# A change to a kernel

A Trainium2 kernel in raw Bass. Each change is traced through the code before it is run; then its result is given, and at the end why.

## The inputs

From the reference program:

~~~python
kernel_name = 'mk_xattn_ffn_d1_seqx_r4_a0ad05'
~~~

The reference program's inputs, by name, type and shape:

~~~text
x: float32 [4, 1024, 256]
ctx_1024: float32 [4, 77, 256]
L0_xattn_Wq: float32 [256, 256]
L0_xattn_Wkv: float32 [256, 512]
L0_xattn_Wout: float32 [256, 256]
L0_xattn_bout: float32 [256]
L0_ffn_w_fc: float32 [1024, 256]
L0_ffn_b_fc: float32 [1024]
L0_ffn_w_proj: float32 [256, 1024]
L0_ffn_b_proj: float32 [256]
~~~

## The kernel

This version passes the check below. Parts that the changes do not touch are left out, as marked.

~~~python
from contextlib import ExitStack
import concourse.bass as bass
from concourse import mybir
F32 = mybir.dt.float32
BF16 = mybir.dt.bfloat16
U32 = mybir.dt.uint32
I32 = mybir.dt.int32
ACT = mybir.ActivationFunctionType
ALU = mybir.AluOpType
AXX = mybir.AxisListType.X
P = 128
B, N, D = 4, 1024, 256
CTX = 77
HEADS, DH = 16, 16
HID = 4 * D
# ... lines 16 to 18 left out
TT = N // P
KT = -(-(CTX + N) // P)
KEYS = KT * P
KD = D // P
KH = HID // P
GH = 4
GROUPS = HEADS // GH
CHUNK = 512
CHUNKS = N // CHUNK
SUB = CHUNK // P
# ... lines 29 to 31 left out
GUARD = SLOTS * DH
ROWS = GUARD + 3
# ... lines 34 to 38 left out
VW = DH + 1
def chunk_steps():
    steps = []
    for c in range(CHUNKS):
        segs = []
        for t in range(KT):
            first = max(c * CHUNK, P * t - CTX) if t else c * CHUNK
            if first < (c + 1) * CHUNK:
                segs.append((t, first, (c + 1) * CHUNK - first))
        while segs:
            t, first, n = segs.pop(0)
            step = [(t, first, n, 0)]
            for s in segs:
                if n + s[2] <= CHUNK and n < CHUNK:
                    step.append((*s, n))
                    segs.remove(s)
                    break
            steps.append((c, step))
    return steps
# ... lines 58 to 78 stand in the diff
        for d, item in ((2, ("hamax", 2 * p)), (3, ("hq", 2 * p)), (4, ("hamax", 2 * p + 1)), (5, ("hq", 2 * p + 1)),
# ... lines 80 to 91 stand in the diff
        at[14 + 2 * t].append(("v", t))
# ... lines 93 to 100 stand in the diff
            at[12 + 16 * i + 2 * n].append(("wT", 4 * i + n))
    for g in range(GROUPS):
        for c in range(CHUNKS):
            s = NS * g + CHUNK_LAST[c] + 2
# ... lines 105 to 123 stand in the diff
    for s in SECTIONS:
        items = [it for k in range(SLOT_N) for it in slot_items(s, k) if it[0] in IN_BANK]
        used = [0] * NBANK
        for n, it in enumerate(items):
            where[s, it] = (n % NBANK, used[n % NBANK])
            used[n % NBANK] += 1
        base[s], step[s] = list(total), used
        total = [a + REPEAT.get(s, 1) * u for a, u in zip(total, used)]
    return where, base, step
BANK_AT, BANK_BASE, BANK_STEP = bank_counts()
class Where:
    def __init__(self, section, att=None, it=0):
        self.section, self.it = section, it
# ... lines 137 to 142 stand in the diff
            self.section == "pro" and used == 0
def build(nc, x, ctx_in, Wq, Wkv, Wout, bout, w_fc, b_fc, w_proj, b_proj, out):
    with ExitStack() as ctx:
        def sb(name, shape, dt=F32):
            return ctx.enter_context(nc.sbuf_tensor(name, shape, dt))
        def sem(name):
            return ctx.enter_context(nc.semaphore(name))
        ident = sb("ident", [P, P])
        ident_b = sb("ident_b", [P, P], BF16)
        mask = sb("mask", [P, P], BF16)
# ... lines 153 to 157 left out
        wq = sb("wq", [P, KD, D])
        wk = sb("wk", [P, KD, D])
        wv = sb("wv", [P, KD, D])
# ... lines 161 to 163 left out
        x_in = sb("x_in", [P, TT, D])
        ctx_rows = sb("ctx_rows", [CTX, D])
# ... lines 166 to 169 left out
        q_stack = sb("q_stack", [P, 2, GH, N], BF16)
# ... lines 171 to 173 left out
        probs = sb("probs", [P, 2, GH, CHUNK])
        o_rows = sb("o_rows", [P, 2, CHUNK])
        o_rec = sb("o_rec", [P, SUB * GH])
        att = sb("att", [P, TT, D])
        attT = sb("attT", [P, 2, KD, P])
# ... lines 179 to 182 left out
        xqT = sb("xqT", [P, 2, KD, P], BF16)
        hid = sb("hid", [P, 2, HID])
        hq = sb("hq", [P, 2, HID], BF16)
        hT = sb("hT", [P, 2, KH, P], BF16)
# ... lines 187 to 190 left out
        squares = sb("squares", [P, 2, CHUNK], BF16)
# ... lines 192 to 195 left out
        over = sb("over", [2 * GH, KD], BF16)
# ... lines 197 to 202 left out
        var = sb("var", [P, SUB])
        rs = sb("rs", [P, SUB])
        rt = sb("rt", [P, SUB])
        amax = sb("amax", [P, 2048 // BLK])
        magic = sb("magic", [P, 2048 // BLK])
        psS = ctx.enter_context(nc.psum_tensor("psS", [P, 4, CHUNK], F32))
        psO = ctx.enter_context(nc.psum_tensor("psO", [P, CHUNK], F32))
        psD = [ctx.enter_context(nc.psum_tensor(f"psD{i}", [P, CHUNK], F32)) for i in range(NBANK)]
        w_loaded = sem("w_loaded")
        w_taken = sem("w_taken")
        consts = sem("consts")
        pool_set = sem("pool_set")
        presets = sem("presets")
        bfc_parts = sem("bfc_parts")
        bfc_placed = sem("bfc_placed")
        dve_w = sem("dve_w")
        x_loaded = sem("x_loaded")
        ctx_loaded = sem("ctx_loaded")
        xres_loaded = sem("xres_loaded")
# ... lines 222 to 228 stand in the diff
        dve_o = sem("dve_o")
        dve_g = sem("dve_g")
        xn_ready = sem("xn_ready")
        pool_mid = sem("pool_mid")
        parts_ready = sem("parts_ready")
        v_copied = sem("v_copied")
        stacked = [sem("stacked0"), sem("stacked1")]
        lead_ready = sem("lead_ready")
        mid_ready = sem("mid_ready")
        squared = sem("squared")
# ... lines 239 to 242 left out
        fcw_loaded = sem("fcw_loaded")
        biases_loaded = sem("biases_loaded")
        bfc_loaded = sem("bfc_loaded")
        guard_scored = sem("guard_scored")
        guard_read = sem("guard_read")
# ... lines 248 to 253 stand in the diff
        o_copied = sem("o_copied")
        att_ready = sem("att_ready")
        x1_ready = sem("x1_ready")
        x1_read = sem("x1_read")
        x1_biased = sem("x1_biased")
# ... lines 259 to 264 stand in the diff
        bfc_rest = x_res[0:3, SUB:TT, :].rearrange("p a b -> p (a b)")
        bias_parts = [xq[0:3, :, :].rearrange("p a b -> p (a b)")] + \
            [hT[0:3, i, :, :].rearrange("p a b -> p (a b)") for i in range(2)]
        block = ctx.enter_context(nc.Block())
        def taken(w, item):
            n, used, _ = w.bank(item)
            return bank_free[n], used + 1
        def read_flag(eng, b):
            eng.wait_ge(flag_ready, b + 1)
            eng.sem_inc(flag_seen, 1)
            return eng.value_load(flag_i[0:1, 0:1], min_val=0, max_val=2 * GH) > 0
        def sections(eng, emit):
# ... lines 277 to 280 left out
            emit(Where("last", B - 1))
            emit(Where("epi"))
        @block.sync
        def _(sp):
            def load(dst, src, s):
                sp.dma_start(dst, src).then_inc(s, 16)
# ... lines 287 to 296 stand in the diff
                load(bfc_rows, b_fc.rearrange("(a d) -> a d", a=1).to_broadcast([3, HID]), bfc_loaded)
                load(wo[:, :, :], Wout.rearrange("(k p) n -> p k n", p=P), biases_loaded)
                load(bout_all[:, :], bout.rearrange("(a d) -> a d", a=1).to_broadcast([P, D]), biases_loaded)
                load(bproj_all[:, :], b_proj.rearrange("(a d) -> a d", a=1).to_broadcast([P, D]), biases_loaded)
            def stack(b, g):
                buf, hf, lo = g % 2, g // 2, 64 * (g % 2)
                sp.wait_ge(parts_ready, b * UNITS + 5 * (hf + 1))
                if not (isinstance(b, int) and b == 0 and g < 2):
                    sp.wait_ge(pair_scored, (b * GROUPS + g - 1) * 2 * NS)
                for s in range(SLOTS):
                    sp.dma_start(q_stack[DH * s:DH * (s + 1), buf, :, :],
                                 q_parts[lo:lo + 64, hf, Q_PART[s], :]).then_inc(stacked[buf], 16)
                    sp.dma_start(k_stack[DH * s:DH * (s + 1), buf, :, :],
                                 k_parts[lo:lo + 64, hf, K_PART[s], :]).then_inc(stacked[buf], 16)
            def place_guard(b, g, guarded):
                with sp.If(guarded):
                    sp.wait_ge(guard_split, (b * GROUPS + g + 1) * 4)
# ... lines 314 to 316 left out
                with sp.Else():
                    sp.sem_inc(guard_placed, 48)
            def emit(w):
                a = w.att
                stages = SECTIONS[w.section]
                if "att" in stages:
                    guarded = read_flag(sp, a)
                    place_guard(a, 0, guarded)
                    if "prep" in stages:
                        sp.wait_ge(parts_ready, UNITS * (a + 1))
                        for c in range(2):
                            load(x_in[:, SUB * c:SUB * (c + 1), :],
                                 x[w.prep].rearrange("(c t p) d -> c p t d", p=P, c=2)[c], x_loaded)
                        load(ctx_rows[:, :], ctx_in[w.prep], ctx_loaded)
                    stack(a, 1)
                    if "weights" in stages:
                        late_loads()
                for k in range(SLOT_N):
                    if "att" in stages and k % NS == NS - 1 and k // NS < GROUPS - 1:
                        place_guard(a, k // NS + 1, guarded)
                    if "att" in stages and k in (NS, 2 * NS):
# ... lines 338 to 340 left out
                    for item in slot_items(w.section, k):
# ... lines 342 to 354 left out
                        if kind == "proj":
                            sp.wait_ge(*taken(w, item))
# ... lines 357 to 361 left out
            for s in y_stored:
                sp.wait_ge(s, 16 * (B * TT // 4 + 1))
        @block.gpsimd
        def _(pool):
            pool.memset(ident[:, :], 0.0).then_inc(pool_mid, 1)
            pool.memset(mask[:, :], 0.0).then_inc(pool_mid, 1)
            pool.wait_ge(pool_mid, 2)
            pool.affine_select(out=ident[:, :], in_=ident[:, :], compare_op=ALU.not_equal, fill=1.0, base=0,
                               pattern=[[-1, P]], channel_multiplier=1).then_inc(pool_mid, 1)
            pool.affine_select(out=mask[:, :], in_=mask[:, :], compare_op=ALU.is_ge, fill=HIDDEN_SCORE, base=0,
                               pattern=[[1, P]], channel_multiplier=-1).then_inc(consts, 1)
            pool.memset(zero[:, :], 0.0).then_inc(consts, 1)
            pool.wait_ge(pool_mid, 3)
            pool.tensor_copy(ident_b[:, :], ident[:, :]).then_inc(consts, 1)
            pool.wait_ge(consts, 3)
            pool.memset(v_aug[:, :, :, DH:VW], 1.0).then_inc(pool_set, 1)
            pool.wait_ge(pool_set, 1)
            pool.memset(k_stack[GUARD:ROWS, :, :, :], 1.0).then_inc(pool_set, 1)
            pool.wait_ge(pool_set, 2)
            pool.memset(q_stack[GUARD:ROWS, :, :, :].bitcast(F32), 0.0).then_inc(pool_set, 1)
# ... lines 382 to 387 stand in the diff
                            pool.wait_ge(biases_loaded, 16 * 3)
                            for t in range(TT):
# ... lines 390 to 405 stand in the diff
                                pool.wait_ge(pv_done, w.att * SLOT_N + NS * (n + 1))
                            pool.tensor_tensor(v_aug[:, :, GH * n:GH * (n + 1), 0:DH],
                                               v_new[:, :, DH * GH * n:DH * GH * (n + 1)]
                                               .rearrange("p t (h d) -> p t h d", d=DH),
# ... lines 410 to 423 stand in the diff
                def exp(k, pair):
                    act.wait_ge(pair_scored, a * 2 * SLOT_N + 2 * k + pair + 1)
                    if k >= 2 or not isinstance(a, int) or a > 0:
                        act.wait_ge(pv_done, a * SLOT_N + k - 1)
                    n = sum(s[2] for s in STEPS[k % NS][1])
                    act.activation(probs[:, k % 2, 2 * pair:2 * pair + 2, 0:n], psS[:, 2 * pair:2 * pair + 2, 0:n],
                                   ACT.Exp, scale=DH ** -0.5).then_inc(probs_ready, 1)
                def copy_o(b, gc):
                    act.wait_ge(pv_done, b * SLOT_N + NS * (gc // CHUNKS) + CHUNK_LAST[gc % CHUNKS] + 1)
                    if gc >= 2 or not isinstance(b, int) or b > 0:
                        act.wait_ge(att_ready, b * GROUPS * CHUNKS + gc - 1)
                    act.copy(o_rows[:, gc % 2, :], psO[:, :]).then_inc(o_copied, 1)
                def read_out(item):
                    kind, t = item
                    n, used, _ = w.bank(item)
# ... lines 439 to 441 left out
                    if kind == "ctxT":
                        last = act.copy(xcT[:, :, 0:CTX], halves[:, :, 0:CTX])
                    if kind == "xnT":
                        last = act.copy(xcT[:, :, CTX + P * t:CTX + P * (t + 1)], halves)
                    if kind == "v":
                        if t == 0 and w.section != "pro":
# ... lines 448 to 454 stand in the diff
                        if t >= 2:
                            act.wait_ge(*taken(w, ("proj", t - 2)))
                        last = act.copy(hT[:, t % 2, :, :].rearrange("p k n -> p (k n)"), ps[:, :].bitcast(BF16))
# ... lines 458 to 464 stand in the diff
                        for s in stacked:
                            act.wait_ge(s, 16 * 2 * SLOTS * (2 * a + hf + 1))
                    act.wait_ge(bank_full[n], used + 1)
                    act.copy(parts[:, hf, 0, lo:hi], psD[n][:, 0:hi - lo]).then_inc(lead_ready, 1)
                    act.wait_ge(*taken(w, item))
                    act.copy(parts[:, hf, 1, lo:hi], rest[:, t % 2, 0:hi - lo]).then_inc(mid_ready, 1)
                if "att" in stages:
                    if w.section == "first":
                        act.wait_ge(presets, 2)
                    exp(0, 0)
                    exp(0, 1)
                if "ffn" in stages:
                    copy_o(w.ffn, GROUPS * CHUNKS - 1)
                for k in range(SLOT_N):
                    attends = "att" in stages and k + 1 < SLOT_N
# ... lines 480 to 485 stand in the diff
                            leading_parts(item)
                        if item[0] == "fc":
                            t, half = item[1] // 2, item[1] % 2
                            n, used, _ = w.bank(item)
                            act.wait_ge(bank_full[n], used + 1)
                            if t >= 2:
                                act.wait_ge(hq_ready, TT * w.ffn + t - 1)
# ... lines 493 to 500 left out
        def _(dve):
            def chain(s, ins, count):
                ins.then_inc(s, 1)
                dve.wait_ge(s, count)
            def layer_norm(src, dst, s, c0):
                for t in range(SUB):
                    last = dve.bn_stats(stats[:, t, :], src[:, t, :])
# ... lines 508 to 527 left out
                for t in range(SUB):
                    last = dve.tensor_scalar(dst[:, t, :], src[:, t, :], mean[:, t:t + 1], rs[:, t:t + 1],
# ... lines 530 to 543 left out
                return dve.tensor_tensor(q.rearrange("p (a k) -> p a k", k=BLK), vb, mb, ALU.subtract)
            def quantise(v, q, n, s, c0):
                exponents(v, n, s, c0)
                return round_off(v, q, n, s, c0)
            dve.memset(xcT[:, :, CTX + N:KEYS], 0.0)
            dve.memset(ones3[:, :], 1.0)
# ... lines 550 to 565 stand in the diff
                                  ident[:, :].rearrange("p (g d h) -> p g h d", g=2, d=DH), AXX,
                                  ALU.add).then_inc(presets, 1)
            def emit(w):
                a = w.att
                stages = SECTIONS[w.section]
                def guard(g):
                    G = a * GROUPS + g
                    with dve.If(guarded):
                        for j in range(GH):
                            for qt in range(TT):
                                dve.wait_ge(guard_scored, G * GH * TT + j * TT + qt + 1)
# ... lines 577 to 587 left out
                    with dve.Else():
                        dve.sem_inc(guard_read, GH * TT)
                        dve.sem_inc(guard_split, 4)
                def handle(item):
                    kind, t = item
                    if kind in IN_BANK and kind not in BY_ACT and kind != "fc":
                        n, used, _ = w.bank(item)
                        ps = psD[n]
                        dve.wait_ge(bank_full[n], used + 1)
                        def evac(ins, ready=None):
                            ins.then_inc(bank_free[n], 1)
                            if ready is not None:
                                dve.wait_ge(bank_free[n], used + 1)
                                dve.sem_inc(ready, 1)
                    if kind == "ln1":
                        dve.wait_ge(x_loaded, 16 * (2 * w.prep + 1 + t) if w.section == "pro" else
                                    16 * 2 * (w.prep + 1))
# ... lines 605 to 611 stand in the diff
                        dve.wait_ge(lead_ready, w.prep * UNITS + t + 1)
# ... lines 613 to 619 stand in the diff
                        c0 = 4 * w.prep
                        dve.wait_ge(*taken(w, ("norm", UNITS - 1)))
                        dve.tensor_reduce(norm_q[:, :], norms[:, :, 0:2], AXX, ALU.max)
                        chain(dve_b, dve.tensor_reduce(norm_k[:, :], norms[:, :, 2:5], AXX, ALU.max), c0 + 1)
                        chain(dve_b, dve.tensor_tensor(norm_q[:, :], norm_q[:, :], norm_k[:, :], ALU.mult), c0 + 2)
                        dve.tensor_scalar(over[:, :], norm_q[:, :], SAFE_SQ, None, ALU.is_gt).then_inc(over_ready, 1)
                    if kind == "flag":
                        c0 = 4 * w.prep + 2
                        chain(dve_b, dve.tensor_reduce(flag_new[:, :], ps[0:1, 0:KD], AXX, ALU.max), c0 + 1)
                        chain(dve_b, dve.tensor_tensor(flag_f[:, :], flag_f[:, :], flag_new[:, :], ALU.max), c0 + 2)
                        dve.sem_inc(bank_free[n], 1)
# ... lines 631 to 649 left out
                    if kind in ("oT", "oTl"):
                        b, t = (a, t) if kind == "oT" else (w.ffn, GROUPS * CHUNKS - 1)
                        g, c = t // CHUNKS, t % CHUNKS
                        rows = ps[:, :].rearrange("p (a b) -> p a b", b=32)
                        dve.reciprocal(o_rec[:, :], rows[:, :, DH]).then_inc(dve_o, 1)
                        dve.wait_ge(dve_o, b * GROUPS * CHUNKS + t + 1)
                        rec = o_rec[:, :].rearrange("p (s j) -> p s j", s=SUB)
                        dst = att[:, SUB * c:SUB * (c + 1), 64 * g:64 * (g + 1)]
                        evac(dve.tensor_tensor(dst.rearrange("p s (j d) -> p s j d", d=DH),
# ... lines 659 to 674 stand in the diff
                        evac(dve.tensor_copy(xqT[:, t % 2, :, :].rearrange("p k n -> p (k n)"),
                                             ps[:, 0:P].bitcast(BF16)))
                    if kind == "hamax":
                        dve.wait_ge(*taken(w, ("fc", 2 * t)))
                        dve.wait_ge(*taken(w, ("fc", 2 * t + 1)))
                        exponents(hid[:, t % 2, :], HID, dve_hq, 4 * (TT * w.ffn + t))
                    if kind == "hq":
                        round_off(hid[:, t % 2, :], hq[:, t % 2, :], HID, dve_hq,
                                  4 * (TT * w.ffn + t)).then_inc(hq_ready, 1)
                    if kind == "proj":
                        dve.wait_ge(x1_biased, 2 * w.ffn + t // SUB + 1)
                        dve.wait_ge(y_stored[t % 4], 16 * (TT // 4 * w.ffn + t // 4 + 1))
# ... lines 687 to 689 left out
                    guard(0)
                for k in range(SLOT_N):
                    if "att" in stages and k % NS == NS - 1 and k // NS < GROUPS - 1:
                        guard(k // NS + 1)
                    for item in slot_items(w.section, k):
                        handle(item)
# ... lines 696 to 705 stand in the diff
                def handle(item):
                    kind, t = item
                    if kind not in IN_BANK:
                        return
                    n, used, fresh = w.bank(item)
                    ps = psD[n]
                    if not fresh:
                        pe.wait_ge(bank_free[n], used)
                    if kind == "ctxT":
                        pe.wait_ge(ctx_loaded, 16 * (w.prep + 1))
                        for kk in range(KD):
                            last = pe.transpose(ps[:, kk * P:kk * P + CTX], ctx_rows[:, kk * P:(kk + 1) * P],
                                                ident[0:CTX, 0:CTX])
                    if kind == "xnT":
                        pe.wait_ge(xn_ready, 2 * w.prep + t // SUB + 1)
# ... lines 721 to 740 stand in the diff
                    if kind == "flag":
                        pe.wait_ge(over_ready, w.prep + 1)
                        last = pe.matmul(ps[:, 0:KD], ones8[:, :], over[:, :], start=True, stop=True)
                    if kind == "wT":
                        i = t % 4
                        pe.wait_ge(w_taken, t // 4 + 1)
                        for kk in range(2):
                            for h in range(2):
                                src = (2 * i + h) * D + kk * P if t < 4 else h * HID + (2 * i + kk) * P
                                last = pe.transpose(ps[:, 64 * (2 * kk + h):64 * (2 * kk + h + 1)].bitcast(BF16),
                                                    w_quant[:, src:src + P], ident_b[:, :])
                    if kind in ("oT", "oTl"):
                        b, t = (a, t) if kind == "oT" else (w.ffn, GROUPS * CHUNKS - 1)
                        pe.wait_ge(o_copied, b * GROUPS * CHUNKS + t + 1)
                        for s in range(SUB):
                            last = pe.transpose(ps[:, s * P:(s + 1) * P], o_rows[:, t % 2, s * P:(s + 1) * P],
# ... lines 757 to 766 stand in the diff
                                             start=(kk == 0), stop=(kk == KD - 1))
                    if kind == "xqT":
                        pe.wait_ge(xq_ready, 2 * w.ffn + t // SUB + 1)
                        for kk in range(KD):
                            last = pe.transpose(ps[:, kk * P // 2:(kk + 1) * P // 2].bitcast(BF16),
                                                xq[:, t % SUB, kk * P:(kk + 1) * P], ident_b[:, :])
                    if kind == "fc":
                        tt, half = t // 2, t % 2
                        cols = slice(512 * half, 512 * (half + 1))
                        pe.wait_ge(*taken(w, ("xqT", tt)))
                        if w.section == "loop" and item == ("fc", 0):
                            pe.wait_ge(bfc_placed, 48)
                        pe.matmul(ps[:, :], ones3[:, :], bfc3[:, cols], start=True, stop=False)
                        for kk in range(KD):
                            last = pe.matmul(ps[:, :], xqT[:, tt % 2, kk, :], wfc[:, kk, cols],
                                             start=False, stop=(kk == KD - 1))
                    if kind == "hT":
                        pe.wait_ge(hq_ready, TT * w.ffn + t + 1)
                        for kk in range(KH):
                            last = pe.transpose(ps[:, kk * P // 2:(kk + 1) * P // 2].bitcast(BF16),
                                                hq[:, t % 2, kk * P:(kk + 1) * P], ident_b[:, :])
                    if kind == "proj":
                        pe.wait_ge(*taken(w, ("hT", t)))
                        for kk in range(KH):
                            last = pe.matmul(ps[:, 0:D], hT[:, t % 2, kk, :], wproj[:, kk, :],
                                             start=(kk == 0), stop=(kk == KH - 1))
                    last.then_inc(bank_full[n], 1)
                def guard(g):
# ... lines 795 to 797 left out
                    with pe.If(guarded):
                        if g or w.section != "first":
                            pe.wait_ge(probs_ready, a * 2 * SLOT_N + 2 * NS * g)
                        for j in range(GH):
                            for qt in range(TT):
                                if j or qt:
                                    pe.wait_ge(guard_read, G * GH * TT + j * TT + qt)
                                keys = CTX + P * (qt + 1)
                                for bank in range(-(-keys // 512)):
                                    lo, hi = 512 * bank, min(512 * (bank + 1), keys)
                                    m0 = max(lo, keys - P)
                                    last = pe.matmul(psS[:, bank, 0:hi - lo],
                                                     q_stack[0:GUARD, buf, j, P * qt:P * (qt + 1)],
                                                     k_stack[0:GUARD, buf, j, lo:hi], start=True, stop=(m0 >= hi))
                                    if m0 < hi:
                                        last = pe.matmul(psS[:, bank, m0 - lo:hi - lo], mask[:, :],
                                                         ident_b[:, m0 - keys + P:hi - keys + P],
                                                         start=False, stop=True)
                                last.then_inc(guard_scored, 1)
                        pe.wait_ge(guard_read, (G + 1) * GH * TT)
                        for qt in range(TT):
                            last = pe.transpose(psS[0:GH, 2 + qt // 4, P * (qt % 4):P * (qt % 4 + 1)],
                                                neg_max[:, qt, :], ident[:, :])
                        last.then_inc(guard_T, 1)
                        pe.wait_ge(guard_placed, 48 * (G + 1))
                    with pe.Else():
                        pe.sem_inc(guard_scored, GH * TT)
                        pe.sem_inc(guard_T, 1)
                def pv(k):
# ... lines 827 to 833 stand in the diff
                        gc = CHUNKS * g + c
                        if gc or w.section != "first":
                            pe.wait_ge(o_copied, a * GROUPS * CHUNKS + gc)
                    for s, (t, first, n, off) in enumerate(segs):
                        for j in range(GH):
                            h = GH * g + j
                            last = pe.matmul(psO[32 * j:32 * j + VW, first - c * CHUNK:first - c * CHUNK + n],
# ... lines 841 to 844 left out
                    last.then_inc(pv_done, 1)
                def score_pair(k, pair):
                    g, (c, segs) = k // NS, STEPS[k % NS]
                    buf = g % 2
                    if k:
# ... lines 850 to 865 stand in the diff
                for k in range(SLOT_N):
                    if "att" in stages and k + 1 < SLOT_N:
                        if (k + 1) % NS == 0:
                            guard((k + 1) // NS)
                        score_pair(k + 1, 0)
# ... lines 871 to 880 left out
def kernel(**inputs):
# ... lines 882 to 887 left out
    for name in _INS:
        a = _np.ascontiguousarray(inputs[name])
        arrays[f"in_{name}_dram"] = a
        args.append(nc.dram_tensor(f"in_{name}_dram", a.shape, _mybir.dt.from_np(a.dtype), kind="ExternalInput").ap())
    shape, dtype = _OUT
    args.append(nc.dram_tensor("out_0_dram", shape, _mybir.dt.from_np(_np.dtype(dtype)), kind="ExternalOutput").ap())
# ... lines 894 to 896 left out
~~~

## The check

Each version is built for the chip and then run in the instruction-level simulator with its race detector on. The run must end, and the outputs must be finite and agree with the reference within bounds. A version can fail by a data race, a semaphore race, a deadlock, NaN or inf, wrong values, a read of memory that it has not written, or a refusal by the build. The simulator fills memory that was never written with NaN and refuses most reads of bytes that still belong to an earlier tile. The race detector takes semaphore waits and drains, with what follows from them, as order. Queue order serves between TensorE's matmuls and transposes, except in the row-tile case below; on another engine it does not order a compute instruction's write after an earlier compute instruction's read, whatever the distance. It also counts as data races, when nothing orders them, two engines on one PSUM bank and 32-partition quadrant, reads included; two matmuls from different row tiles of one tiling mode into one bank and quadrant; and two Pool instructions in which different Q7 cores both read or both write the same 16 partitions, the cores being counted from each operand's start partition. A wait on an engine's compute instruction covers its earlier compute instructions. Most reads of SBUF or PSUM bytes last written under another tensor's name are refused, padding included.

## Change 1, to the kernel above

~~~diff
--- before.py
+++ after.py
@@ -58,21 +58,23 @@
 STEPS = chunk_steps()
 NS = len(STEPS)
 SLOT_N = GROUPS * NS
+def diagonal(seg):
+    t, first, n, _ = seg
+    return max(min(P * t - CTX + P, first + n) - first, 0)
+CUT_STEPS = [sum(any(diagonal(s) for s in segs) for _, segs in STEPS[:i]) for i in range(NS + 1)]
 CHUNK_LAST = [max(i for i, (c, _) in enumerate(STEPS) if c == cc) for cc in range(CHUNKS)]
 UNITS = 10
+PIECE = (0, 2, 1, 3, 4)
 K_COLS = [(0, 512), (512, 1024), (1024, KEYS)]
 def plan():
     at = [[] for _ in range(SLOT_N)]
-    at[1].append(("oTl", 0))
-    for t in range(TT):
-        s = t if t < SUB else t + 1
-        at[s].append(("attT", t))
-        at[s + 1].append(("wout", t))
-    for c, s in enumerate((5, 21)):
-        at[s].append(("ln2", c))
-        at[s + 2].append(("q2", c))
-    for p in range(TT // 2):
-        s = 9 + 10 * p
+    at[0].append(("oTl", 0))
+    for i in range(SUB):
+        at[1 + i].append(("attT", SUB + i))
+        at[2 + i].append(("wout", SUB + i))
+    at[7].append(("ln2", 1))
+    at[18].append(("q2", 1))
+    for p, s in enumerate((3, 14, 25, 35)):
         for t in (2 * p, 2 * p + 1):
             at[s].append(("xqT", t))
             at[s + 1] += [("fc", 2 * t), ("fc", 2 * t + 1)]
@@ -80,12 +82,17 @@
                         (5, ("hT", 2 * p)), (6, ("proj", 2 * p)), (7, ("hT", 2 * p + 1)), (8, ("proj", 2 * p + 1))):
             at[s + d].append(item)
     at[14].append(("xres", 0))
+    for i in range(SUB):
+        at[42 + i // 2].append(("attT", i))
+        at[43 + i // 2].append(("wout", i))
+    at[45].append(("ln2", 0))
+    at[47].append(("q2", 0))
     at[3].append(("ctxT", 0))
-    at[2].append(("ln1", 0))
-    at[6].append(("ln1", 1))
+    at[1].append(("ln1", 0))
+    at[5].append(("ln1", 1))
     for t in range(TT):
         at[4 + t if t < SUB else 5 + t].append(("xnT", t))
-    for n, s in enumerate((13, 15, 17, 20, 22, 28, 30, 32, 35, 37)):
+    for n, s in enumerate((13, 15, 17, 19, 21, 27, 29, 31, 33, 36)):
         at[s].append(("qk", n))
         at[s + 3].append(("norm", n))
     for t in range(KT):
@@ -93,8 +100,8 @@
     at[32] += [("vcopy", 0), ("vcopy", 1)]
     at[37].append(("vcopy", 2))
     at[SLOT_N - 1].append(("vcopy", 3))
-    at[41].append(("over", 0))
-    at[43].append(("flag", 0))
+    at[40].append(("over", 0))
+    at[42].append(("flag", 0))
     for i in range(2):
         at[8 + 16 * i].append(("wquant", i))
         for n in range(4):
@@ -105,19 +112,57 @@
             if s < SLOT_N:
                 at[s].append(("oT", CHUNKS * g + c))
     return at
+def first_plan():
+    items = [("ctxT", 0), ("ln1", 0), ("arrange", 0)] + [("xnT", t) for t in range(SUB)] + [("qk", 0), ("ln1", 1), ("qk", 1)]
+    items += [("xnT", t) for t in range(SUB, TT)]
+    for n in range(UNITS):
+        if n >= 2:
+            items.append(("qk", n))
+        if n >= 1:
+            items.append(("norm", n - 1))
+        if n >= 2:
+            items.append(("v", n - 2))
+    items += [("v", KT - 1), ("norm", UNITS - 1)]
+    return [items + [("over", 0), ("flag", 0)] + [("vcopy", g) for g in range(GROUPS)]]
+def last_plan():
+    def fc(t):
+        return [("fc", 2 * t), ("fc", 2 * t + 1)]
+    items = [("xqT", 0), *fc(0), ("oTl", 0), ("xqT", 1), ("attT", 4), ("attT", 5), ("hamax", 0), ("wout", 4), *fc(1),
+             ("hq", 0), ("wout", 5), ("attT", 6), ("attT", 7), ("xqT", 2), ("hamax", 1), ("hT", 0), ("wout", 6),
+             ("wout", 7), *fc(2), ("hq", 1), ("proj", 0), ("ln2", 1), ("xqT", 3), ("hT", 1), *fc(3), ("hamax", 2),
+             ("proj", 1), ("hq", 2), ("q2", 1), ("hamax", 3), ("hT", 2), ("xqT", 4), *fc(4), ("proj", 2)]
+    for t in range(3, TT):
+        items.append(("hq", t))
+        if t + 2 < TT:
+            items.append(("xqT", t + 2))
+        if t + 1 < TT:
+            items.append(("hamax", t + 1))
+        items.append(("hT", t))
+        if t + 2 < TT:
+            items += fc(t + 2)
+        items.append(("proj", t))
+    return [items]
 PLAN = plan()
+PLANS = {"pro": first_plan(), "epi": last_plan()}
 STAGE = {k: "ffn" for k in ("oTl", "attT", "wout", "ln2", "q2", "xqT", "fc", "hamax", "hq", "hT", "proj")}
 STAGE.update({k: "prep" for k in ("ctxT", "ln1", "xnT", "qk", "norm", "v", "vcopy", "over", "flag")})
 STAGE.update({k: "weights" for k in ("wquant", "wT")})
 STAGE["oT"] = STAGE["xres"] = "att"
+STAGE["arrange"] = "prep"
 IN_BANK = ("attT", "wout", "xqT", "fc", "hT", "proj", "ctxT", "xnT", "qk", "norm", "v", "flag", "oT", "oTl", "wT")
 NBANK = 3
 BY_ACT = ("ctxT", "xnT", "v", "attT", "hT")
 SECTIONS = {"pro": ("prep",), "first": ("att", "prep", "weights"), "loop": ("att", "ffn", "prep"),
             "last": ("att", "ffn"), "epi": ("ffn",)}
 REPEAT = {"loop": B - 2}
+def stage_of(item):
+    kind, t = item
+    if kind in ("attT", "wout") and t < SUB or kind in ("ln2", "q2") and t == 0:
+        return "att"
+    return STAGE[kind]
 def slot_items(section, k):
-    return [it for it in PLAN[k] if STAGE[it[0]] in SECTIONS[section]]
+    plan = PLANS.get(section, PLAN)
+    return [it for it in plan[k] if stage_of(it) in SECTIONS[section]] if k < len(plan) else []
 def bank_counts():
     where, base, step = {}, {}, {}
     total = [0] * NBANK
@@ -137,6 +182,8 @@
         self.att = att
         self.ffn = B - 1 if section == "epi" else (None if att is None else att - 1)
         self.prep = 0 if section == "pro" else (None if att is None else att + 1)
+    def batch(self, item):
+        return self.att if stage_of(item) == "att" else self.ffn
     def bank(self, item):
         n, used = BANK_AT[self.section, item]
         return n, BANK_BASE[self.section][n] + used + self.it * BANK_STEP[self.section][n], \
@@ -222,7 +269,7 @@
         xres_biased = sem("xres_biased")
         bank_full = [sem(f"bank_full{i}") for i in range(NBANK)]
         bank_free = [sem(f"bank_free{i}") for i in range(NBANK)]
-        dve_init = sem("dve_init")
+        w_arranged = sem("w_arranged")
         dve_ln = [sem("dve_ln1"), sem("dve_ln2")]
         dve_hq = sem("dve_hq")
         dve_qk = sem("dve_qk")
@@ -248,6 +295,8 @@
         guard_T = sem("guard_T")
         guard_split = sem("guard_split")
         guard_placed = sem("guard_placed")
+        pool_seen = sem("pool_seen")
+        hidden = sem("hidden")
         pair_scored = sem("pair_scored")
         probs_ready = sem("probs_ready")
         pv_done = sem("pv_done")
@@ -259,6 +308,7 @@
         xq_ready = sem("xq_ready")
         hq_ready = sem("hq_ready")
         y_stored = [sem(f"y_stored{i}") for i in range(4)]
+        wqk_rows = [hid[:, i, 0:KD * D].rearrange("p (k n) -> p k n", k=KD) for i in range(2)]
         w_rows = hid[:, :, :].rearrange("p a b -> p (a b)")
         w_quant = hq[:, :, :].rearrange("p a b -> p (a b)")
         bfc_rows = x_res[0:3, 0:SUB, :].rearrange("p a b -> p (a b)")
@@ -287,10 +337,10 @@
             for s in y_stored:
                 sp.sem_inc(s, 16)
             load(x_in[:, 0:SUB, :], x[0, 0:CHUNK].rearrange("(t p) d -> p t d", p=P), x_loaded)
-            load(wk[:, :, :], Wkv[:, 0:D].rearrange("(k p) n -> p k n", p=P), w_loaded)
-            load(wq[:, :, :], Wq.rearrange("(k p) n -> p k n", p=P), w_loaded)
+            load(ctx_rows[:, :], ctx_in[0], ctx_loaded)
+            load(wqk_rows[0], Wq.rearrange("(k p) n -> p k n", p=P), w_loaded)
+            load(wqk_rows[1], Wkv[:, 0:D].rearrange("(k p) n -> p k n", p=P), w_loaded)
             load(x_in[:, SUB:TT, :], x[0, CHUNK:N].rearrange("(t p) d -> p t d", p=P), x_loaded)
-            load(ctx_rows[:, :], ctx_in[0], ctx_loaded)
             load(wv[:, :, :], Wkv[:, D:2 * D].rearrange("(k p) n -> p k n", p=P), w_loaded)
             def late_loads():
                 load(w_rows.rearrange("p (t d) -> p t d", d=D), w_fc.rearrange("(t p) d -> p t d", p=P), fcw_loaded)
@@ -382,6 +432,8 @@
             pool.wait_ge(pool_set, 3)
             def emit(w):
                 for k in range(SLOT_N):
+                    if "att" in SECTIONS[w.section]:
+                        hide(w.att, k)
                     for kind, n in slot_items(w.section, k):
                         if kind == "xres":
                             pool.wait_ge(xres_loaded, 16 * (w.att + 1))
@@ -390,16 +442,17 @@
                                 pool.tensor_tensor(x_res[:, t, :], x_res[:, t, :], bout_all[:, :],
                                                    ALU.add).then_inc(xres_biased, 1)
                         if kind == "qk":
-                            hf, u = n // 5, n % 5
+                            hf, u = n // 5, PIECE[n % 5]
                             parts, lo, hi = (q_parts, CHUNK * u, CHUNK * (u + 1)) if u < 2 else \
                                 (k_parts, *K_COLS[u - 2])
+                            if n >= 2:
+                                pool.wait_ge(*taken(w, ("norm", n - 2)))
+                            pool.wait_ge(lead_ready, w.prep * UNITS + n + 1)
+                            pool.tensor_tensor(squares[:, n % 2, 0:hi - lo], parts[:, hf, 0, lo:hi],
+                                               parts[:, hf, 0, lo:hi], ALU.mult).then_inc(squared, 1)
                             pool.wait_ge(mid_ready, w.prep * UNITS + n + 1)
                             pool.tensor_tensor(parts[:, hf, 2, lo:hi], rest[:, n % 2, 0:hi - lo],
                                                parts[:, hf, 1, lo:hi], ALU.subtract).then_inc(parts_ready, 1)
-                            if n >= 2:
-                                pool.wait_ge(*taken(w, ("norm", n - 2)))
-                            pool.tensor_tensor(squares[:, n % 2, 0:hi - lo], parts[:, hf, 0, lo:hi],
-                                               parts[:, hf, 0, lo:hi], ALU.mult).then_inc(squared, 1)
                         if kind == "vcopy":
                             pool.wait_ge(*taken(w, ("v", KT - 1)))
                             if w.section != "pro":
@@ -410,14 +463,34 @@
                                                zero[:, :].unsqueeze(2).unsqueeze(3).to_broadcast([P, KT, GH, DH]),
                                                ALU.add).then_inc(v_copied, 1)
                         if kind == "ln2":
-                            pool.wait_ge(x1_read, 2 * w.ffn + n + 1)
+                            pool.wait_ge(x1_read, 2 * w.batch((kind, n)) + n + 1)
                             for t in range(SUB):
                                 last = pool.tensor_tensor(x1[:, SUB * n + t, :], x1[:, SUB * n + t, :],
                                                           bproj_all[:, :], ALU.add)
                             last.then_inc(x1_biased, 1)
+            def hide(a, k):
+                g, (c, segs) = k // NS, STEPS[k % NS]
+                cut = [(seg, diagonal(seg)) for seg in segs if diagonal(seg) > 0]
+                if not cut:
+                    return
+                pool.wait_ge(probs_ready, a * 2 * SLOT_N + 2 * k + 2)
+                pool.sem_inc(pool_seen, 1)
+                for (t, first, n, off), m in cut:
+                    block = probs[:, k % 2, :, off:off + m]
+                    last = pool.affine_select(out=block, in_=block, compare_op=ALU.is_ge, fill=0.0,
+                                              base=first - (P * t - CTX), pattern=[[0, GH], [1, m]],
+                                              channel_multiplier=-1)
+                last.then_inc(hidden, 1)
             sections(pool, emit)
         @block.scalar
         def _(act):
+            def arrange():
+                for i, wt in enumerate((wq, wk)):
+                    act.wait_ge(w_loaded, 16 * 2)
+                    for kk in range(KD):
+                        act.copy(wt[:, kk, :].rearrange("p (g d h) -> p g d h", g=GROUPS, d=DH),
+                                 wqk_rows[i][:, kk, :].rearrange("p (g h d) -> p g d h", g=GROUPS, d=DH)
+                                 ).then_inc(w_arranged, 1)
             def emit(w):
                 a = w.att
                 stages = SECTIONS[w.section]
@@ -448,7 +521,7 @@
                             act.wait_ge(v_copied, GROUPS * w.prep)
                         last = act.copy(v_new[:, t, :], ps[:, 0:D])
                     if kind == "attT":
-                        if t >= 2:
+                        if t % SUB >= 2:
                             act.wait_ge(*taken(w, ("wout", t - 2)))
                         last = act.copy(attT[:, t % 2, :, :], halves)
                     if kind == "hT":
@@ -458,7 +531,7 @@
                     last.then_inc(bank_free[n], 1)
                 def leading_parts(item):
                     t = item[1]
-                    hf, u = t // 5, t % 5
+                    hf, u = t // 5, PIECE[t % 5]
                     n, used, _ = w.bank(item)
                     parts, lo, hi = (q_parts, CHUNK * u, CHUNK * (u + 1)) if u < 2 else (k_parts, *K_COLS[u - 2])
                     if w.section != "pro" and u == 0:
@@ -480,6 +553,8 @@
                     if attends:
                         exp(k + 1, 0)
                     for item in slot_items(w.section, k):
+                        if item[0] == "arrange":
+                            arrange()
                         if item[0] in BY_ACT:
                             read_out(item)
                         if item[0] == "qk":
@@ -550,16 +625,6 @@
             dve.memset(ones8[:, :], 1.0)
             dve.memset(flag_f[:, :], 0.0)
             dve.memset(psO[:, :], 0.0).then_inc(presets, 1)
-            def arrange(wt, c0):
-                for kk in range(KD):
-                    chain(dve_init, dve.tensor_copy(
-                        amax_w[:, kk, :].rearrange("p (g d h) -> p g d h", g=GROUPS, d=DH),
-                        wt[:, kk, :].rearrange("p (g h d) -> p g d h", g=GROUPS, d=DH)), c0 + kk + 1)
-                chain(dve_init, dve.tensor_copy(wt[:, :, :], amax_w[:, :, :]), c0 + KD + 1)
-            amax_w = hid[:, 0, 0:KD * D].rearrange("p (k n) -> p k n", k=KD)
-            dve.wait_ge(w_loaded, 16 * 3)
-            arrange(wk, 0)
-            arrange(wq, KD + 1)
             dve.wait_ge(consts, 3)
             with nc.allow_low_precision("zeros and ones"):
                 dve.tensor_reduce(head_sum[:, :].rearrange("p (g h) -> p g h", g=2),
@@ -605,7 +670,7 @@
                         layer_norm(x_in[:, SUB * t:SUB * (t + 1), :], x_in[:, SUB * t:SUB * (t + 1), :], dve_ln[0],
                                    15 * (2 * w.prep + t)).then_inc(xn_ready, 1)
                     if kind == "qk":
-                        hf, u = t // 5, t % 5
+                        hf, u = t // 5, PIECE[t % 5]
                         parts, lo, hi = (q_parts, CHUNK * u, CHUNK * (u + 1)) if u < 2 else (k_parts, *K_COLS[u - 2])
                         if t >= 2:
                             dve.wait_ge(parts_ready, w.prep * UNITS + t - 1)
@@ -613,7 +678,7 @@
                         evac(dve.tensor_tensor(rest[:, t % 2, 0:hi - lo], ps[:, 0:hi - lo], parts[:, hf, 0, lo:hi],
                                                ALU.subtract))
                     if kind == "norm":
-                        hf, u = t // 5, t % 5
+                        hf, u = t // 5, PIECE[t % 5]
                         lo, hi = (CHUNK * u, CHUNK * (u + 1)) if u < 2 else K_COLS[u - 2]
                         evac(dve.tensor_reduce(norms[:, hf, u:u + 1], ps[0:2 * GH, 0:hi - lo], AXX, ALU.max))
                     if kind == "over":
@@ -659,16 +724,18 @@
                                                rows[:, :, 0:DH].rearrange("p (s j) d -> p s j d", s=SUB),
                                                rec.unsqueeze(3).to_broadcast([P, SUB, GH, DH]), ALU.mult), att_ready)
                     if kind == "wout":
-                        dve.wait_ge(xres_biased, TT * w.ffn + t + 1)
+                        dve.wait_ge(xres_biased, TT * w.batch(item) + t + 1)
                         evac(dve.tensor_tensor(x1[:, t, :], ps[:, 0:D], x_res[:, t, :], ALU.add), x1_ready if t == TT - 1 else None)
                     if kind == "ln2":
-                        c0 = 20 * (2 * w.ffn + t)
+                        c0 = 20 * (2 * w.batch(item) + t)
                         dve.wait_ge(*taken(w, ("wout", SUB * (t + 1) - 1)))
                         chain(dve_ln[1], layer_norm(x1[:, SUB * t:SUB * (t + 1), :], xn2[:, :, :], dve_ln[1], c0),
                               c0 + 16)
                         dve.sem_inc(x1_read, 1)
                     if kind == "q2":
-                        c0 = 20 * (2 * w.ffn + t)
+                        c0 = 20 * (2 * w.batch(item) + t)
+                        if w.section == "first":
+                            dve.wait_ge(bfc_placed, 48)
                         quantise(xn2[:, :, :].rearrange("p t d -> p (t d)"), xq[:, :, :].rearrange("p t d -> p (t d)"),
                                  SUB * D, dve_ln[1], c0 + 16).then_inc(xq_ready, 1)
                     if kind == "xqT":
@@ -696,10 +763,7 @@
             sections(dve, emit)
         @block.tensor
         def _(pe):
-            pe.wait_ge(consts, 3)
-            pe.wait_ge(presets, 2)
-            pe.wait_ge(pool_set, 3)
-            pe.wait_ge(dve_init, 2 * (KD + 1))
+            pe.wait_ge(consts, 1)
             def emit(w):
                 a = w.att
                 stages = SECTIONS[w.section]
@@ -721,20 +785,26 @@
                         for kk in range(KD):
                             last = pe.transpose(ps[:, kk * P:(kk + 1) * P], x_in[:, t, kk * P:(kk + 1) * P], ident[:, :])
                     if kind == "qk":
-                        hf, u = t // 5, t % 5
+                        hf, u = t // 5, PIECE[t % 5]
                         wt, lo, hi = (wq, CTX + CHUNK * u, CTX + CHUNK * (u + 1)) if u < 2 else (wk, *K_COLS[u - 2])
-                        pe.wait_ge(*taken(w, ("xnT", TT - 1)))
+                        if w.section == "pro" and t == 0:
+                            pe.wait_ge(w_arranged, 2 * KD)
+                        pe.wait_ge(*taken(w, ("xnT", SUB - 1 if hi <= CTX + CHUNK else TT - 1)))
                         for kk in range(KD):
                             last = pe.matmul(ps[:, 0:hi - lo], wt[:, kk, hf * P:(hf + 1) * P], xcT[:, kk, lo:hi],
                                              start=(kk == 0), stop=(kk == KD - 1))
                     if kind == "v":
+                        if w.section == "pro" and t == 0:
+                            pe.wait_ge(w_loaded, 16 * 3)
                         pe.wait_ge(*taken(w, ("xnT", TT - 1)))
                         for kk in range(KD):
                             last = pe.matmul(ps[:, 0:D], xcT[:, kk, P * t:P * (t + 1)], wv[:, kk, :],
                                              start=(kk == 0), stop=(kk == KD - 1))
                     if kind == "norm":
-                        hf, u = t // 5, t % 5
+                        hf, u = t // 5, PIECE[t % 5]
                         lo, hi = (CHUNK * u, CHUNK * (u + 1)) if u < 2 else K_COLS[u - 2]
+                        if w.section == "pro" and t == 0:
+                            pe.wait_ge(presets, 2)
                         pe.wait_ge(squared, w.prep * UNITS + t + 1)
                         last = pe.matmul(ps[0:2 * GH, 0:hi - lo], head_sum[:, :], squares[:, t % 2, 0:hi - lo],
                                          start=True, stop=True)
@@ -757,10 +827,12 @@
                                                 ident[:, :])
                     if kind == "attT":
                         if t in (0, SUB):
-                            pe.wait_ge(att_ready, GROUPS * CHUNKS * w.ffn + GROUPS * CHUNKS - 1 + t // SUB)
+                            pe.wait_ge(att_ready, GROUPS * CHUNKS * (w.batch(item) + 1) - 1 + t // SUB)
                         for kk in range(KD):
                             last = pe.transpose(ps[:, kk * P:(kk + 1) * P], att[:, t, kk * P:(kk + 1) * P], ident[:, :])
                     if kind == "wout":
+                        if w.section == "first" and t == 0:
+                            pe.wait_ge(biases_loaded, 16 * 3)
                         pe.wait_ge(*taken(w, ("attT", t)))
                         for kk in range(KD):
                             last = pe.matmul(ps[:, 0:D], attT[:, t % 2, kk, :], wo[:, kk, :],
@@ -827,7 +899,10 @@
                     g, (c, segs) = k // NS, STEPS[k % NS]
                     i = k % NS
                     first_of_chunk = i == 0 or i - 1 in CHUNK_LAST
-                    pe.wait_ge(probs_ready, a * 2 * SLOT_N + 2 * k + 2)
+                    if CUT_STEPS[i + 1] > CUT_STEPS[i]:
+                        pe.wait_ge(hidden, (a * GROUPS + g) * CUT_STEPS[NS] + CUT_STEPS[i + 1])
+                    else:
+                        pe.wait_ge(probs_ready, a * 2 * SLOT_N + 2 * k + 2)
                     if i == 0:
                         pe.wait_ge(v_copied, a * GROUPS + g + 1)
                     if first_of_chunk:
@@ -850,16 +925,13 @@
                         pe.wait_ge(probs_ready, a * 2 * SLOT_N + 2 * (k - 1) + pair + 1)
                     for j in (2 * pair, 2 * pair + 1):
                         for t, first, n, off in segs:
-                            diag = P * t - CTX
-                            m = min(diag + P, first + n) - first
                             last = pe.matmul(psS[:, j, off:off + n], k_stack[0:ROWS, buf, j, P * t:P * (t + 1)],
-                                             q_stack[0:ROWS, buf, j, first:first + n], start=True, stop=(m <= 0))
-                            if m > 0:
-                                last = pe.matmul(psS[:, j, off:off + m], ident_b[:, :],
-                                                 mask[:, first - diag:first - diag + m], start=False, stop=True)
+                                             q_stack[0:ROWS, buf, j, first:first + n], start=True, stop=True)
                     last.then_inc(pair_scored, 1)
                 if "att" in stages:
                     guarded = read_flag(pe, a)
+                    if w.section == "first":
+                        pe.wait_ge(pool_set, 3)
                     guard(0)
                     score_pair(0, 0)
                     score_pair(0, 1)
~~~

### Trace

1. Hunks in order:
 - `diagonal`, `CUT_STEPS`, `PIECE` are new. `plan()` moves slots, and `attT`/`wout` 0..3 with `ln2`/`q2` 0 go to slots 42-47.
 - `first_plan`, `last_plan`, `PLANS`, `stage_of`, `slot_items` are new or changed, and `w.batch` picks the batch.
 - Semaphores: `w_arranged` replaces `dve_init`; `pool_seen` and `hidden` are added. `wqk_rows` aliases `hid`.
 - SP reorders its opening loads.
 - Pool: `hide`, and `squares` before the third part.
 - ACT: `arrange`, `t % SUB` for `attT`. DVE: arrange and its `w_loaded` wait removed, `bfc_placed` wait in `q2`.
 - PE: opening waits scattered, `pv` waits on `hidden`, mask matmuls removed.

2. Sizes. KT = 9. Chunk 0 has segment lengths 512, 461, 333, 205, 77, giving steps {0},{1},{2,4},{3}. Chunk 1 has five full segments, then {5},{6,8},{7}. NS = 12, SLOT_N = 48, CHUNK_LAST = [3, 11]. Every chunk-0 step is cut; in chunk 1 tile 4 and the last three steps are. CUT_STEPS[12] = 8, and one `hidden` increment per cut step matches `(a * GROUPS + g) * CUT_STEPS[NS] + CUT_STEPS[i + 1]`.

3. Does `affine_select` hide the right elements? It keeps where `first - (P*t - CTX) + x - p >= 0`. Key row p of tile t stands at query 128t + p - 77, so this is the causal rule. Tile 0: base 77, m = 51. Tile 1: first 51, base 0, m = 128. Tile 4 in chunk 1: first 512, base 77, m = 51. Tile 8: base 0, m = 77; padding rows p >= 77 are cleared in all 77 columns. The values agree with the removed mask matmuls. `probs` is fp32 SBUF, legal for Pool.

4. Is `probs` ordered? Pool waits `probs_ready` 2k+2; PE waits `hidden`, which follows; ACT rewrites the buffer at k+2 after `pv_done` for k. Two selects of one step touch columns 0..127 and 333..409. Ordered.

5. Could Pool block the pipeline? `hide(a, k)` precedes the items of slot k. A `qk` item waits on ACT of slot k, whose `exp(k+1, 0)` needs `pv(k-1)`, needing only `hide(k-1)`. `vcopy` 3 at slot 47 waits for `pv(47)`, and `hide(47)` came before it. No cycle.

6. Exponentials of unmasked future scores: without the flag, the norm product limit covers all queries and keys, hidden ones included. In the guarded branch the subtracted maximum is causal, so a future score could overflow before fill 0 replaces it. That needs extreme drawn inputs; the printed lines do not show them.

7. Output rows. `oT` 6 stands at slot 12*3+3+2 = 41. `attT` 0 at 42 waits `att_ready` 8(a+1)-1 = 8a+7, met by items 0..6. `attT` 4 waits 8(ffn+1), met by `oTl`. For t = 0, 1 ACT takes no `wout` wait; the earlier readers `wout` 6, 7 precede the transpose on PE, and `bank_full` covers them.

8. `x1` and its counts. The order is ln2(b,0) at 45, ln2(b,1) at the next section's 7; starts 20(2b+t) increase in that order. `xres_biased` is raised at slot 14, before `wout` 0 at 43. `proj` 0..3 of the former batch end at slot 22, so chunk 0 of `x1` is free. `proj` 7 reads chunk 1 at 43, and wout 4 comes at slot 2 of the next section. Lines 342-354 of SP, with the `x_res` reload, are left out.

9. Is `xq` or `magic` overwritten too soon? `q2` 1 at 18 follows `xqT` 3 at 14; `q2` 0 at 47 follows `xqT` 7 at 35. Slot 18 also has `hamax` 3, whose exponents must survive until `hq` 3 at 19: `q2` is appended first in `plan()`, so it runs before `hamax`. In the last plan `hq` 2, `q2` 1, `hamax` 3 stand in that order. No clobber. In "first", `xq` still holds bias parts until `bfc_placed` 48, which DVE now awaits. The line issuing those DMAs is unseen.

10. Opening weights. ACT waits `w_loaded` 32, while three DMAs share that semaphore and `wv` is issued without a wait. The Trainium skill's DMA page says in-flight DMAs on one semaphore can fill a count early on silicon. Does the detector object? The checked kernel already has `x_loaded` at 16 with both `x_in` loads issued back to back enough to be in flight on SP, and that wait is accepted. The new wait has the same form: same queue, prefix count. This is a residual risk.

11. `arrange` has four copies, hence `w_arranged` 4 = 2*KD; PE waits it at `qk` 0. The permutation is the former one. `w_rows` is loaded into `hid` only after `parts_ready` 10, which follows ACT's reads. `v` 0 waits `w_loaded` 48.

12. Scattered PE waits. `consts` 1 comes from the mask select, behind `ident` on Pool. `norm` 0 waits `presets` 2, covering `head_sum`, `ones8`, the `psO` zeros and the `xcT` padding; `norm` 0 precedes `qk` 4, the first padding reader. `pool_set` 3 follows `consts` 3, so it covers `ident_b` and `mask` before "first" uses them.

13. `PIECE`: `qk` 0 reads `xcT` 77..588 and `qk` 1 reads 0..511; both wait only for `xnT` 3, whose columns end at 588. `qk` 5 and 6 likewise wait only for `xnT` 3; the others wait `xnT` 7. Stacking waits for five whole units, so the reordering is hidden from it. `over` at 40 follows `norm` 9 at 39. `norm` n-2 precedes each `qk` n: `qk` 9 at 36, `norm` 7 at 34.

14. Last plan buffers: fc(2) follows `hq` 0, fc(3) follows `hq` 1, and fc(5) follows `hq` 3; `hq` 4 follows `proj` 2. The first plan likewise keeps `norm` n-2 before `qk` n, and `ln1` 1 before `xnT` 4. Neither plan shows a circular wait.

15. Weighing: no certain fault emerges. The riskiest new access is ACT reading `wqk_rows` on the shared count `w_loaded` 32; in the simulator the same-queue order that already serves `x_loaded` closes it. For `probs`, `pe.wait_ge(hidden, ...)` closes the new write. The forecast is a pass, with a semaphore race as the main alternative.

Verdict before the run: it passes the check (chance of passing: 79 in 100).

### Result

The version failed with a semaphore race.

~~~text
SemaphoreRace: DVE (I-3194) waits for semaphore $108 x_loaded >= 16, which can be met by SP (I-56) (incremented it to 16) and also by SP (I-60) (incremented it to 32): on hardware the wait may pass after either.
~~~

## Trying a fix

The message says that DVE's `x_loaded >= 16` wait, which is `ln1` 0 in "pro", can be met by I-56, the first `x_in` load, or by I-60, the second. DMA packets spread over engines, so the second load's increments are not ordered after all of the first's. Formerly DVE first waited `w_loaded` 48, whose last DMA `wv` followed both `x_in` loads, so both were over. The change removed that wait with the old `arrange`, so step 10's precedent does not hold. ACT's new `w_loaded` wait for 16 * 2 has the same slip against `wv`, formerly hidden by waiting for 48. Each later increment must follow the counted ones. SP can wait before issuing the second `x_in` load and before `wv`; consumers and counts then stay unchanged.

~~~diff
--- before.py
+++ after.py
@@ -341,5 +341,7 @@
             load(wqk_rows[0], Wq.rearrange("(k p) n -> p k n", p=P), w_loaded)
             load(wqk_rows[1], Wkv[:, 0:D].rearrange("(k p) n -> p k n", p=P), w_loaded)
+            sp.wait_ge(x_loaded, 16)
             load(x_in[:, SUB:TT, :], x[0, CHUNK:N].rearrange("(t p) d -> p t d", p=P), x_loaded)
+            sp.wait_ge(w_loaded, 16 * 2)
             load(wv[:, :, :], Wkv[:, D:2 * D].rearrange("(k p) n -> p k n", p=P), w_loaded)
             def late_loads():
~~~

SP issues I-60's load only after `x_loaded` has reached 16, and `wv` only after `w_loaded` has reached 32, so neither uncounted increment can meet the early wait. Both waits depend only on loads already issued, so they add no cycle, and every total stays the same. The main risk is a second fault hidden behind this early one, likely in unprinted lines, in the moved `q2` or in the `xres` or `bfc_placed` work. Chance of passing: 77 in 100.

The patched version passed the check.

The pass confirms that holding back the second `x_in` load ends the reported race. It was not run on a chip, and no run tested the wait before `wv` alone. The patch cures the fault but gives up the overlap of each held load with those it waits for. "Each later increment must follow the counted ones" is too strict: an increment ordered after the wait itself is safe too. Nor was a slip on `w_loaded` "formerly hidden": the old wait took that semaphore's full count, so the partial wait on ACT is new with the change.

## Why change 1 failed

The Trainium skill's DMA page gives the rule: the engines of a DMA, 16 for these 128-partition loads, each add 1 as they finish, and two DMAs in flight can fill one count together. What protected these lines was `dve.wait_ge(w_loaded, 16 * 3)`, a full count.

A chip could be harmed: some engines may finish both loads while another still owes rows of the first, and `layer_norm` reads stale `x_in`.

The trace in hindsight. Step 10 went wrong. It cited the right rule, then closed with "that wait is accepted", assuming `x_loaded` 16 was proved safe as a form. It did not ask what preceded it on DVE. Step 1 had listed "arrange and its `w_loaded` wait removed" for DVE, yet no later step listed what went with that wait.

Step 10's own suspicion, ACT's `w_loaded` 32 against three DMAs, was sound and should have stood; the patched version holds `wv` back until that count is reached. Step 15 repeats the error with "same-queue order ... closes it": the DMA page says completion is not FIFO per issuing engine. The counts of step 2, 12 steps per group and 8 of them cut, hold.

To carry over. When a change removes a wait on a DMA's full count, look for later waits on partial counts of other semaphores, fed by DMAs issued earlier on that queue. If DMAs in flight share one and the wait asks for less than their full total, the removed wait may have been what made it safe.
